# A change to a kernel

A Trainium2 kernel in raw Bass. Each change is traced through the code before it is run; then its result is given, and at the end why.

## The inputs

The reference program's inputs, by name, type and shape:

~~~text
x: float32 [3125, 64]
src: int32 [53125]
dst: int32 [53125]
edge_attr_32: float32 [53125, 32]
L0_gnn_W_f: float32 [160, 64]
L0_gnn_b_f: float32 [64]
L0_gnn_W_s: float32 [160, 64]
L0_gnn_b_s: float32 [64]
L0_gnn_gamma: float32 [64]
L0_gnn_beta: float32 [64]
L1_gnn_W: float32 [11, 64, 64]
L1_gnn_bias: float32 [64]
~~~

## The kernel

This version passes the check below. Parts that the changes do not touch are left out, as marked.

~~~python
from contextlib import ExitStack
import concourse.bass as bass
from concourse import mybir
ALU = mybir.AluOpType
ACT = mybir.ActivationFunctionType
F32 = mybir.dt.float32
BF16 = mybir.dt.bfloat16
F16 = mybir.dt.float16
I32 = mybir.dt.int32
U32 = mybir.dt.uint32
AX = mybir.AxisListType.X
N, F, E, EF = 3125, 64, 53125, 32
NB, BN = 25, 125
F2 = 2 * F
ET = 128
NT = 416
QUADS = NT // 4
HALF = 4
BODIES = QUADS // (2 * HALF)
CT = 18
CAP = CT * ET
SLOTS = NB * CAP
# ... lines 23 to 35 stand in the diff
    def __init__(self, eng, sem, base=0):
        self.eng, self.sem, self.base, self.n = eng, sem, base, 0
    def __call__(self, ins):
        ins.then_inc(self.sem, 1)
        self.n += 1
        self.eng.wait_ge(self.sem, self.base + self.n)
# ... lines 42 to 91 stand in the diff
        def sb(name, shape, dt):
            return ctx.enter_context(nc.sbuf_tensor(name, shape, dt))
        w = OSN // 2
        onehot = big[:, 0:w].bitcast(BF16)
        before_in_tile = big[:, w:2 * w].bitcast(BF16)
        tile_total = big[:, 2 * w:3 * w].bitcast(BF16)
        keep = big[:, 3 * w:4 * w].bitcast(BF16)
        before = big[:, 4 * w:4 * w + OSN]
# ... lines 100 to 144 left out
        groups = [(b, min(4, NB - b)) for b in range(0, NB, 4)]
        with nc.Block() as block:
# ... lines 147 to 254 left out
            def _(a):
                a.wait_ge(var_ready, 1)
                a.activation(var[:, :], var[:, :], ACT.Sqrt).then_inc(sd_ready, 1)
                for i, (c, n) in enumerate(chunks):
                    a.wait_ge(ranks_mm, i + 1)
                    a.copy(before_in_tile[:, c:c + n], bank[2 + i % 2][:, 0:n]).then_inc(evac_tile, 1)
                for i, (b, nb) in enumerate(groups):
                    a.wait_ge(h0t_mm, i + 1)
                    a.copy(h0t[0:F, b * BN:(b + nb) * BN], bank[i % 2][0:F, 0:nb * BN]).then_inc(h0t_ready, 1)
                for i, (b, nb) in enumerate(groups):
                    a.wait_ge(q_mm, i + 1)
                    if i >= 2:
                        a.wait_ge(tab_q[i % 2], 16 * (i // 2))
                    a.copy(q_out[:, i % 2, 0:nb * F2], bank[4 + i % 2][0:BN, 0:nb * F2]).then_inc(q_copied, 1)
            @block.tensor
            def _(pe):
# ... lines 271 to 280 left out
                for i, (b, nb) in enumerate(groups):
                    if i >= 2:
                        pe.wait_ge(h0t_ready, i - 1)
                    for k in range(nb):
                        ins = pe.transpose(bank[i % 2][0:F, k * BN:(k + 1) * BN], h0[:, (b + k) * F:(b + k + 1) * F],
                                           ident[0:BN, 0:BN])
                    ins.then_inc(h0t_mm, 1)
                pe.wait_ge(h0t_ready, len(groups))
                pe.wait_ge(evac_total, len(chunks))
                pe.wait_ge(weights, 16 * 15)
                for i, (b, nb) in enumerate(groups):
# ... lines 292 to 294 left out
                    for k in range(nb):
                        stat = h0t[:, (b + k) * BN:(b + k + 1) * BN]
                        ins = pe.matmul(bank[i % 2][0:BN, k * F2:(k + 1) * F2], stat, w_pq[:, 0:F2],
                                        start=True, stop=True)
                    ins.then_inc(p_mm, 1)
                    for k in range(nb):
                        stat = h0t[:, (b + k) * BN:(b + k + 1) * BN]
                        ins = pe.matmul(bank[4 + i % 2][0:BN, k * F2:(k + 1) * F2], stat, w_pq[:, F2:2 * F2],
                                        start=True, stop=True)
                    ins.then_inc(q_mm, 1)
                    if i == 1:
                        pe.wait_ge(rmax_ready, 1)
                        pe.transpose(bank[6][0:1, 0:128], row_max[:, :], ident[:, :]).then_inc(rmax_t, 1)
def layer_norm(v, step, x3, h3, s3, mean, var, var_ready, sd_ready):
# ... lines 309 to 311 left out
    step(v.tensor_tensor(h3, x3, mean[:, :].unsqueeze(2).to_broadcast(shape), ALU.subtract))
    step(v.tensor_tensor(s3, h3, h3, ALU.mult))
    step(v.tensor_reduce(var[:, :], s3, AX, ALU.add))
    v.tensor_scalar(var[:, :], var[:, :], 1.0 / F, EPS, ALU.mult, ALU.add).then_inc(var_ready, 1)
    v.wait_ge(sd_ready, 1)
# ... lines 317 to 333 stand in the diff
        attr = sb("attr", [128, 2, HALF * ET], F32)
        idx = sb("idx", [128, 2, 2, 4 * HALF], I32)
# ... lines 336 to 341 stand in the diff
        uses = 2 * BODIES
# ... lines 343 to 348 stand in the diff
                        sp.dma_start(table[b * CAP:(b + 1) * CAP, :].rearrange("(p j) w -> p (j w)", p=128)[
                            :, g * G * RW:(g + 1) * G * RW], blank[:, :]).then_inc(s["f_blank"], 16)
                with sp.Fori(0, BODIES) as i:
                    for h in range(2):
                        sp.wait_ge(s["f_attr_used"][h], r * BODIES + i)
                        sp.dma_start(attr[:, h, :], t["attr"][:, bass.ds((i * 2 + h) * (HALF * ET), HALF * ET)]
                                     ).then_inc(s["f_attr"][h], 16)
            @block.tensor
            def _(pe):
                with pe.Fori(0, BODIES) as i:
                    for h in range(2):
                        use = (r * BODIES + i) * 2 + h
                        pe.wait_ge(s["f_attr"][h], (r * BODIES + i) * 16 + 16)
                        for b in range(HALF):
                            pe.wait_ge(s["f_sum_free"], use * HALF + b + 1)
                            ins = pe.matmul(bank[b][:, :], attr[:, h, b * ET:(b + 1) * ET], we_quad[:, :],
                                            start=True, stop=True)
                            ins.then_inc(s["f_attr_mm"], 1)
                        pe.wait_ge(s["f_attr_mm"], use * HALF + HALF)
                        pe.sem_inc(s["f_attr_used"][h], 1)
            @block.vector
            def _(v):
# ... lines 371 to 376 stand in the diff
                    step(v.tensor_scalar(tmp[:, :], tmp[:, :], MAGIC, MAGIC, ALU.add, ALU.subtract))
                    step(v.scalar_tensor_tensor(out=where[:, :], in0=tmp[:, :], scalar=-float(ET), in1=rank[:, :],
                                                op0=ALU.mult, op1=ALU.add))
                    step(v.scalar_tensor_tensor(out=where[:, :], in0=where[:, :], scalar=float(CT), in1=tmp[:, :],
                                                op0=ALU.mult, op1=ALU.add))
# ... lines 382 to 388 left out
                v.sem_inc(s["f_sum_free"], HALF * 1)
                with v.Fori(0, BODIES) as i:
                    for h in range(2):
# ... lines 392 to 394 left out
                        v.tensor_copy(idx[:, h, 1, :], slot_i[:, bass.ds(col, 4 * HALF)]).then_inc(s["f_idx"], 1)
                        for b in range(HALF):
# ... lines 397 to 399 left out
                            v.wait_ge(s["f_attr_mm"], use * HALF + b + 1)
                            ins = v.tensor_tensor(rec[:, b, :, 0:F2], bank[b][:, :].rearrange("p (q f) -> p q f", f=F2),
                                                  q_rows[:, b, :, :], ALU.add)
                            ins.then_inc(s["f_sum_free"], 1)
            @block.gpsimd
            def _(pool):
                hold(pool, s["f_passed"], s["f_blank"], (r + 1) * (16 * NB * NG))
                with pool.Fori(0, BODIES) as i:
                    for h in range(2):
# ... lines 409 to 418 left out
                        for b in range(HALF):
                            hold(pool, s["f_passed"], s["f_sum_free"], use * HALF + b + 1 + HALF)
                            for q in range(4):
                                k = 4 * b + q
                                pool.indirect_dma_start(
                                    table, bass.IndirectOffsetOnAxis(ap=idx[:, h, 1, k:k + 1].bitcast(U32), axis=0),
                                    rec[:, b, q, :], None, bounds_check=SLOTS - 1, oob_is_err=False
# ... lines 426 to 579 stand in the diff
                    for j in range(G):
# ... lines 581 to 633 stand in the diff
        def sb(name, shape, dt):
            return ctx.enter_context(nc.sbuf_tensor(name, shape, dt))
        x1 = sb("x1", [BN, NB * F], F32)
        h = sb("h", [BN, NB * F], F32)
        y = [sb(f"y{i}", [BN, NB, F2], F16) for i in range(2)]
        w_hop = sb("w_hop", [F, (HOPS + 1) * F], F32)
# ... lines 640 to 642 left out
        spread = sb("spread", [BN, F], F32)
# ... lines 644 to 646 left out
        ht = sb("ht", [F, 2, 4 * BN], F32)
        agg = sb("agg", [BN, 4 * F], F32)
        scaled = sb("scaled", [BN, 4 * F], F32)
        loaded, dv, act_s, pe_s = sem("h_loaded"), sem("h_dve"), sem("h_act"), sem("h_pe")
# ... lines 651 to 658 left out
        def over_nodes(v, step, data, result, k):
            v.sem_inc(stat_in, 1)
# ... lines 661 to 667 left out
        groups = [(b, min(4, NB - b)) for b in range(0, NB, 4)]
        with nc.Block() as block:
            @block.sync
            def _(sp):
                sp.dma_start(x1[:, :], t["x"]).then_inc(loaded, 16)
                sp.dma_start(h[:, :], h0_dram).then_inc(loaded, 16)
                sp.dma_start(w_hop[:, :], t["w_hop"]).then_inc(weights, 16)
            @block.tensor
            def _(pe):
                for k, data in ((1, message), (2, h)):
                    pe.wait_ge(stat_in, k)
                    for i in range(4):
                        n = min(CH, NB * F - i * CH)
                        ins = pe.matmul(bank[i][0:BN, 0:n], ones[0:BN, 0:BN], data[:, i * CH:i * CH + n],
                                        start=True, stop=True)
                    ins.then_inc(stat_mm, 1)
            @block.scalar
            def _(a):
                a.wait_ge(var_ready, 1)
                a.activation(spread[:, :], spread[:, :], ACT.Sqrt)
                a.activation(dinv[:, :], dinv[:, :], ACT.Sqrt).then_inc(sd_ready, 1)
                a.wait_ge(var_ready, 2)
                a.activation(var[:, :], var[:, :], ACT.Sqrt).then_inc(sd_ready, 1)
            @block.vector
            def _(v):
# ... lines 693 to 716 left out
                v.tensor_scalar(var[:, :], var[:, :], 1.0 / F, EPS, ALU.mult, ALU.add).then_inc(var_ready, 1)
# ... lines 718 to 729 left out
                step(v.tensor_copy(y[0][:, :, 0:F], m3))
                step(v.tensor_tensor(y[0][:, :, F:F2], m3, y[0][:, :, 0:F], ALU.subtract))
                step(v.tensor_scalar(down[:, :], down[:, :], 0.5, None, ALU.mult))
        y_ready, hop_mm, turned, ht_copied, out_mm = (sem(n) for n in ("y_ready", "hop_mm", "turned", "ht_copied", "out_mm"))
        h_order = sem("h_order")
        final = sem("final")
        acc_bank, hop_bank, turn_bank = bank[0:4], bank[4:7], bank[7]
        NGR = len(groups)
        PAIR = 2
# ... lines 739 to 778 stand in the diff
                    for i, (b, nb) in enumerate(groups):
                        a.wait_ge(turned, k * NGR + i + 1)
                        a.wait_ge(out_mm, k * NGR + i)
                        a.copy(ht[:, 0, 0:nb * BN], turn_bank[0:F, 0:nb * BN]).then_inc(ht_copied, 1)
                copies(0)
                with a.Fori(0, HOPS) as k:
                    copies(k + 1)
            @block.vector
            def _(v):
                per = NGR * 6 + 2
                v.sem_inc(y_ready, NGR)
                with v.Fori(0, HOPS // PAIR) as kk:
                    for p in range(PAIR):
                        k = kk * PAIR + p
                        step = Order(v, h_order, k * per)
                        nxt = y[1 - p]
                        for i, (b, nb) in enumerate(groups):
                            v.wait_ge(y_ready, (k + 1) * NGR + i)
                            v.wait_ge(hop_mm, k * NGR + i + 1)
                            ps = hop_bank[i % 3][0:BN, 0:nb * F2].rearrange("p (q f) -> p q f", f=F2)
                            ag = agg[:, 0:nb * F].rearrange("p (q f) -> p q f", f=F)
                            sc = scaled[:, 0:nb * F].rearrange("p (q f) -> p q f", f=F)
                            shape = [BN, nb, F]
                            step(v.tensor_copy(sc, ps[:, :, F:F2]))
                            step(v.tensor_tensor(ag, ps[:, :, 0:F], sc, ALU.add))
                            step(v.tensor_tensor(ag, ag, up[:, b:b + nb].unsqueeze(2).to_broadcast(shape), ALU.mult))
                            v.wait_ge(turned, k * NGR + i + 1)
                            step(v.tensor_tensor(h3[:, b:b + nb, :], ag, h3[:, b:b + nb, :], ALU.subtract))
# ... lines 807 to 809 left out
                            v.tensor_tensor(nxt[:, b:b + nb, F:F2], sc, nxt[:, b:b + nb, 0:F],
                                            ALU.subtract).then_inc(y_ready, 1)
                        v.wait_ge(y_ready, (k + 2) * NGR)
# ... lines 813 to 815 left out
                v.wait_ge(out_mm, (HOPS + 1) * NGR)
                step(v.tensor_tensor(x3, x3, consts[:, 2 * F:3 * F].unsqueeze(1).to_broadcast(full), ALU.add))
                for i in range(4):
                    n = min(CH, NB * F - i * CH)
                    ins = v.tensor_tensor(x1[:, i * CH:i * CH + n], x1[:, i * CH:i * CH + n], bank[i][0:BN, 0:n], ALU.add)
                ins.then_inc(final, 1)
            @block.sync
            def _(sp):
                sp.wait_ge(final, 1)
                sp.dma_start(out, x1[:, :]).then_inc(stored, 16)
                sp.wait_ge(stored, 16)
def kernel(x, src, dst, edge_attr_32, L0_gnn_W_f, L0_gnn_b_f, L0_gnn_W_s, L0_gnn_b_s, L0_gnn_gamma, L0_gnn_beta,
# ... lines 828 to 840 left out
    consts = np.concatenate([np.asarray(L0_gnn_gamma), np.asarray(L0_gnn_beta), np.asarray(L1_gnn_bias)])
# ... lines 842 to 844 left out
        "dst": tiles(dst, 0),
# ... lines 846 to 861 left out
~~~

## The check

Each version is built for the chip and then run in the instruction-level simulator with its race detector on. The run must end, and the outputs must be finite and agree with the reference within bounds. A version can fail by a data race, a semaphore race, a deadlock, NaN or inf, wrong values, a read of memory that it has not written, or a refusal by the build. The simulator fills memory that was never written with NaN and refuses most reads of bytes that still belong to an earlier tile.

## Change 1, to the kernel above

~~~diff
--- before.py
+++ after.py
@@ -23,13 +23,14 @@
 G = 6
 NG = CT // G
 RW = F2 + 2
-WB = 4
+WB = 3
 WIN = WB * BN
 HP = 3 * F + 1
 HOPS = 10
 MAGIC = 12582912.0
 FAR = 1.0e6
 EPS = 1e-5
+EXP_AND_LOG = 6
 CH = 512
 OSN = NB * NT
 class Order:
@@ -42,50 +43,50 @@
 def hold(eng, passed, sem, value):
     eng.wait_ge(sem, value)
     eng.sem_inc(passed, 1)
+class Memory:
+    pass
 def program(nc, t, out):
+    m = Memory()
     with ExitStack() as top:
-        def sem(name):
-            return top.enter_context(nc.semaphore(name))
         def dram(name, shape, dt):
             return nc.dram_tensor(name, shape, dt).ap()
         def sbuf(ctx, name, shape, dt):
             return ctx.enter_context(nc.sbuf_tensor(name, shape, dt))
-        qtab = dram("qtab", [N, F2], F32)
-        ptab = dram("ptab", [NB, BN, 3 * F2], BF16)
-        h0_dram = dram("h0_dram", [BN, NB * F], F32)
-        table = dram("table", [SLOTS, RW], F32)
-        bank = [top.enter_context(nc.psum_tensor(f"bank{i}", [128, CH], F32)) for i in range(8)]
+        m.qtab = dram("qtab", [N, F2], F32)
+        m.ptab = dram("ptab", [NB, BN, 3 * F2], BF16)
+        m.h0_dram = dram("h0_dram", [BN, NB * F], F32)
+        m.table = dram("table", [SLOTS, RW], F32)
+        m.bank = [top.enter_context(nc.psum_tensor(f"bank{i}", [128, CH], F32)) for i in range(8)]
         counts_words = (NB * N + 1) // 2
-        big = sbuf(top, "big", [128, counts_words], F32)
-        counts = big[0:BN, :].bitcast(F16)[:, 0:NB * N]
-        ident = sbuf(top, "ident", [128, 128], F32)
-        ones = sbuf(top, "ones", [128, 128], F32)
-        deg = sbuf(top, "deg", [BN, NB], F32)
-        message = sbuf(top, "message", [BN, NB * F], F32)
-        consts = sbuf(top, "consts", [BN, 3 * F], F32)
+        m.big = sbuf(top, "big", [128, counts_words], F32)
+        m.counts = m.big[0:BN, :].bitcast(F16)[:, 0:NB * N]
+        m.ident = sbuf(top, "ident", [128, 128], F32)
+        m.ones = sbuf(top, "ones", [128, 128], F32)
+        m.deg = sbuf(top, "deg", [BN, NB], F32)
+        m.message = sbuf(top, "message", [BN, NB * F], F32)
+        m.consts = sbuf(top, "consts", [BN, 3 * F], F32)
         with ExitStack() as edges:
-            ident16 = sbuf(edges, "ident16", [128, 128], F16)
-            iota16 = sbuf(edges, "iota16", [128, CH], F16)
-            src_dst = sbuf(edges, "src_dst", [128, NT, 2], F32)
-            dst_i = sbuf(edges, "dst_i", [128, NT], I32)
-            blk = sbuf(edges, "blk", [128, NT], F32)
-            rank = sbuf(edges, "rank", [128, NT], F32)
-            slot_i = sbuf(edges, "slot_i", [128, NT], I32)
-            rounds_i = sbuf(edges, "rounds_i", [1, 1], I32)
-            we_quad = sbuf(edges, "we_quad", [128, 4 * F2], F32)
-            prelude(nc, top, t, locals())
-            rounds = nc.values_load(rounds_i[0:1, 0:1], min_val=1, max_val=(E + CAP - 1) // CAP)
+            m.ident16 = sbuf(edges, "ident16", [128, 128], F16)
+            m.iota16 = sbuf(edges, "iota16", [128, CH], F16)
+            m.src_dst = sbuf(edges, "src_dst", [128, NT, 2], F32)
+            m.dst_i = sbuf(edges, "dst_i", [128, NT], I32)
+            m.blk = sbuf(edges, "blk", [128, NT], F32)
+            m.rank = sbuf(edges, "rank", [128, NT], F32)
+            m.rounds_i = sbuf(edges, "rounds_i", [1, 1], I32)
+            m.we_quad = sbuf(edges, "we_quad", [128, 4 * F2], F32)
+            prelude(nc, top, t, m)
+            rounds = nc.values_load(m.rounds_i[0:1, 0:1], min_val=1, max_val=(E + CAP - 1) // CAP)
             sems = edge_semaphores(top, nc)
             with nc.Fori(0, rounds) as r:
-                first_pass(nc, t, r, sems, locals())
-                second_pass(nc, r, sems, locals())
-        hops(nc, top, t, out, locals())
+                first_pass(nc, t, r, sems, m)
+                second_pass(nc, r, sems, m)
+        hops(nc, top, t, out, m)
 def prelude(nc, top, t, m):
-    big, bank, ident, ones = m["big"], m["bank"], m["ident"], m["ones"]
-    ident16, iota16, src_dst, dst_i = m["ident16"], m["iota16"], m["src_dst"], m["dst_i"]
-    blk, rank, rounds_i, we_quad = m["blk"], m["rank"], m["rounds_i"], m["we_quad"]
-    message, consts, deg = m["message"], m["consts"], m["deg"]
-    qtab, ptab, h0_dram = m["qtab"], m["ptab"], m["h0_dram"]
+    big, bank, ident, ones = m.big, m.bank, m.ident, m.ones
+    ident16, iota16, src_dst, dst_i = m.ident16, m.iota16, m.src_dst, m.dst_i
+    blk, rank, rounds_i, we_quad = m.blk, m.rank, m.rounds_i, m.we_quad
+    message, consts, deg = m.message, m.consts, m.deg
+    qtab, ptab, h0_dram = m.qtab, m.ptab, m.h0_dram
     with ExitStack() as ctx:
         def sem(name):
             return ctx.enter_context(nc.semaphore(name))
@@ -317,17 +318,17 @@
     step(v.reciprocal(var[:, :], var[:, :]))
     step(v.tensor_tensor(h3, h3, var[:, :].unsqueeze(2).to_broadcast(shape), ALU.mult))
 def edge_semaphores(top, nc):
-    names = """f_passed f_slots f_blank f_idx f_attr_mm f_sum_free f_rec_ready f_order s_order s_group s_src_hot s_base s_base_mm
-    s_dst_hot s_ot_mm s_ot s_p_mm s_pre s_abs s_exp s_log s_h s_h1 s_r s_h2 s_parts s_msg_mm s_msg_free s_cnt_mm
-    s_cnt_free s_zero""".split()
+    names = """f_passed f_slots f_blank f_idx f_attr_mm f_sum_free f_rec_ready f_order f_zero f_zeroed s_clip s_passed s_order
+    s_used s_hot_free s_src_hot s_base s_base_mm s_dst_hot s_ot_mm s_ot s_p_mm s_pre s_neg s_exp s_log s_gate_log
+    s_gate s_h s_h1 s_r s_h2 s_parts s_msg_mm s_msg_free s_cnt_mm s_cnt_free""".split()
     s = {n: top.enter_context(nc.semaphore(n)) for n in names}
     for n, k in (("f_attr", 2), ("f_attr_used", 2), ("f_gathered", HALF), ("f_scattered", HALF), ("s_loaded", NG)):
         s[n] = [top.enter_context(nc.semaphore(f"{n}{i}")) for i in range(k)]
     return s
 def first_pass(nc, t, r, s, m):
-    bank, table, qtab = m["bank"], m["table"], m["qtab"]
-    src_dst, dst_i, slot_i, blk, rank = m["src_dst"], m["dst_i"], m["slot_i"], m["blk"], m["rank"]
-    we_quad, counts = m["we_quad"], m["counts"]
+    bank, table, qtab = m.bank, m.table, m.qtab
+    src_dst, dst_i, blk, rank = m.src_dst, m.dst_i, m.blk, m.rank
+    we_quad, counts = m.we_quad, m.counts
     with ExitStack() as ctx:
         def sb(name, shape, dt):
             return ctx.enter_context(nc.sbuf_tensor(name, shape, dt))
@@ -336,6 +337,8 @@
         q_rows = sb("q_rows", [128, HALF, 4, F2], F32)
         rec = sb("rec", [128, HALF, 4, RW], F32)
         where = sb("where", [128, NT], F32)
+        slot_i = sb("slot_i", [128, NT], I32)
+        zero = sb("zero", [BN, N // 5], F16)
         tmp = sb("tmp", [128, NT], F32)
         tmp2 = sb("tmp2", [128, NT], F32)
         blank = sb("blank", [128, G * RW], F32)
@@ -343,6 +346,11 @@
         with nc.Block() as block:
             @block.sync
             def _(sp):
+                with sp.If(r < 1):
+                    sp.wait_ge(s["f_zero"], 1)
+                    for d in range(NB):
+                        sp.dma_start(counts[:, d * N:(d + 1) * N].rearrange("p (a n) -> p a n", a=5),
+                                     zero[:, :].unsqueeze(1).to_broadcast([BN, 5, N // 5])).then_inc(s["f_zeroed"], 16)
                 sp.wait_ge(s["f_slots"], r + 1)
                 for b in range(NB):
                     for g in range(NG):
@@ -371,6 +379,7 @@
                 if True:
                     step = Order(v, s["f_order"], r * 11)
                     step(v.memset(blank[:, :], 0.0))
+                    v.memset(zero[:, :], 0.0).then_inc(s["f_zero"], 1)
                     v.memset(blank[:, :].rearrange("p (g w) -> p g w", w=RW)[:, :, F2:F2 + 1], -1.0
                              ).then_inc(s["f_slots"], 1)
                     step(v.tensor_scalar(tmp[:, :], rank[:, :], 1.0 / ET, 0.5 / ET - 0.5, ALU.mult, ALU.add))
@@ -426,154 +435,209 @@
                                 ).then_inc(s["f_scattered"][b], 16)
                 for b in range(HALF):
                     hold(pool, s["f_passed"], s["f_scattered"][b], (r + 1) * (64 * uses))
+                hold(pool, s["f_passed"], s["f_zeroed"], 16 * NB)
+                with pool.If(r < 1):
+                    pool.sem_inc(s["s_cnt_free"], 3)
+                    pool.sem_inc(s["s_used"], NG)
+                    pool.sem_inc(s["s_hot_free"], NG)
 def second_pass(nc, r, s, m):
-    bank, table, ptab, counts = m["bank"], m["table"], m["ptab"], m["counts"]
-    ident16, iota16, ones, message, deg = m["ident16"], m["iota16"], m["ones"], m["message"], m["deg"]
+    bank, table, ptab, counts = m.bank, m.table, m.ptab, m.counts
+    ident16, iota16, ones, message, deg = m.ident16, m.iota16, m.ones, m.message, m.deg
     with ExitStack() as ctx:
         def sb(name, shape, dt):
             return ctx.enter_context(nc.sbuf_tensor(name, shape, dt))
         rec = sb("rec2", [128, NG, G, RW], F32)
         p_blk = sb("p_blk", [BN, NG, 3 * F2], BF16)
         src_hot = sb("src_hot", [128, NG, G, 128], F16)
-        dst_hot = sb("dst_hot", [128, G, WIN], F16)
+        dst_hot = sb("dst_hot", [128, 2, G // 2, WIN + 1], F16)
         src_hot_t = sb("src_hot_t", [BN, G * ET], F16)
-        absv = sb("absv", [128, G, F], F32)
-        expg = sb("expg", [128, G, F], F32)
-        exps = sb("exps", [128, G, F], F32)
+        neg = sb("neg", [128, G, F2], F32)
+        gate = sb("gate", [128, G, F], F32)
         hval = sb("hval", [128, G, F], F32)
-        parts = sb("parts", [128, G, HP + 1], BF16)
+        parts = sb("parts", [128, NG, G, HP + 1], BF16)
         base_f = sb("base_f", [1, NG, G], F32)
         base_n = sb("base_n", [1, NG, G], F32)
         base_i = sb("base_i", [1, NG, G], I32)
-        dst_rel = sb("dst_rel", [128, G], F32)
-        p_bank = bank[0:2]
-        ot_bank, msg_bank, base_bank = bank[2], bank[3], bank[4]
-        cnt_bank = bank[5:8]
-        def fold(ap):
-            return ap.rearrange("p (a j) f -> p a j f", a=2)
+        dst_rel = sb("dst_rel", [128, NG, G], F32)
+        p_bank, ot_bank, msg_bank, base_bank, cnt_bank = bank[0:2], bank[2], bank[3], bank[4], bank[5:8]
+        H = G // 2
+        LAST = NB - 1
+        def group(b, g):
+            return (r * NB + b) * NG + g
+        def run(eng, opening, turn, closing):
+            opening()
+            for g in range(NG):
+                turn(0, g, (0, g - 1) if g else None, (0, g + 1) if g + 1 < NG else (1, 0))
+            with eng.Fori(1, LAST) as b:
+                for g in range(NG):
+                    turn(b, g, (b, g - 1) if g else (b - 1, NG - 1), (b, g + 1) if g + 1 < NG else (b + 1, 0))
+            for g in range(NG):
+                turn(LAST, g, (LAST, g - 1) if g else (LAST - 1, NG - 1), (LAST, g + 1) if g + 1 < NG else None)
+            closing()
         with nc.Block() as block:
             @block.sync
             def _(sp):
                 with sp.Fori(0, NB) as b:
                     for g in range(NG):
-                        n = (r * NB + b) * NG + g
-                        sp.wait_ge(s["s_group"], n + 1)
+                        sp.wait_ge(s["s_used"], group(b, g) + 1)
                         rows = table[bass.ds(b * CAP, CAP), :].rearrange("(p j) w -> p j w", p=128)
                         sp.dma_start(rec[:, g, :, :], rows[:, g * G:(g + 1) * G, :]).then_inc(s["s_loaded"][g], 16)
                         sp.dma_start(p_blk[:, g, :], ptab[bass.ds(b, 1), :, :].rearrange("o p f -> (o p) f")
                                      ).then_inc(s["s_loaded"][g], 16)
             @block.vector
             def _(v):
+                per_group, per_sums = 4, 3
+                per_block = NG * per_group + per_sums
+                per_round = NB * per_block
+                def steps(b, g):
+                    late = per_sums if g == 0 and not (isinstance(b, int) and b == 0) else 0
+                    return r * per_round + b * per_block + (per_group + g * per_group - late)
                 def hots(order, b, g):
-                    step = order
-                    n = (r * NB + b) * NG + g
+                    n = group(b, g)
                     v.wait_ge(s["s_loaded"][g], (r * NB + b) * 32 + 32)
+                    v.wait_ge(s["s_hot_free"], n + 1)
                     for j in range(G):
                         ins = v.tensor_scalar(src_hot[:, g, j, 0:BN], iota16[:, 0:BN], rec[:, g, j, F2:F2 + 1], None,
                                               ALU.is_equal)
                     ins.then_inc(s["s_src_hot"], 1)
-                    step(v.tensor_scalar(base_f[:, g, :], rec[0:1, g, :, F2 + 1], 1.0 / BN, 0.5 / BN - 0.5,
-                                         ALU.mult, ALU.add))
-                    step(v.tensor_scalar(base_f[:, g, :], base_f[:, g, :], MAGIC, MAGIC, ALU.add, ALU.subtract))
-                    step(v.tensor_scalar(base_f[:, g, :], base_f[:, g, :], float(NB - WB), None, ALU.min))
+                    order(v.tensor_scalar(base_f[:, g, :], rec[0:1, g, :, F2 + 1], 1.0 / BN, 0.5 / BN - 0.5,
+                                          ALU.mult, ALU.add))
+                    order(v.tensor_scalar(base_f[:, g, :], base_f[:, g, :], MAGIC, MAGIC, ALU.add, ALU.subtract))
+                    order(v.tensor_scalar(base_f[:, g, :], base_f[:, g, :], float(NB - WB), None, ALU.min))
                     v.tensor_scalar(base_i[:, g, :], base_f[:, g, :], float(N), None, ALU.mult)
                     v.tensor_scalar(base_n[:, g, :], base_f[:, g, :], float(BN), None, ALU.mult).then_inc(s["s_base"], 1)
-                def dst_hots(order, b, g):
-                    step = order
-                    n = (r * NB + b) * NG + g
-                    v.wait_ge(s["s_base_mm"], n + 1)
-                    step(v.tensor_tensor(dst_rel[:, :], rec[:, g, :, F2 + 1], base_bank[:, 0:G], ALU.subtract))
-                    v.wait_ge(s["s_cnt_mm"], n * G)
-                    for j in range(G):
-                        ins = v.tensor_scalar(dst_hot[:, j, 0:WIN], iota16[:, 0:WIN], dst_rel[:, j:j + 1], None,
-                                              ALU.is_equal)
+                def targets(order, b, g):
+                    v.wait_ge(s["s_base_mm"], group(b, g) + 1)
+                    order(v.tensor_tensor(dst_rel[:, g, :], rec[:, g, :, F2 + 1], base_bank[:, 0:G], ALU.subtract))
+                def dst_hots(b, g, half, before):
+                    if before is not None:
+                        v.wait_ge(s["s_cnt_mm"], group(*before) * G + (half + 1) * H)
+                    for j in range(half * H, (half + 1) * H):
+                        ins = v.tensor_scalar(dst_hot[:, half, j % H, 0:WIN], iota16[:, 0:WIN], dst_rel[:, g, j:j + 1],
+                                              None, ALU.is_equal)
                     ins.then_inc(s["s_dst_hot"], 1)
                 def pre(b, g):
-                    n = (r * NB + b) * NG + g
+                    n = group(b, g)
                     v.wait_ge(s["s_p_mm"], n + 1)
-                    cur = fold(rec[:, g, :, 0:F2])
                     for a in range(2):
-                        ins = v.tensor_tensor(cur[:, a, :, :], cur[:, a, :, :],
-                                              p_bank[a][:, 0:3 * F2].rearrange("p (j f) -> p j f", f=F2), ALU.add)
-                    ins.then_inc(s["s_pre"], 1)
-                    v.wait_ge(s["s_pre"], n + 1)
-                    v.tensor_scalar(rec[:, g, :, 0:F], rec[:, g, :, 0:F], -80.0, None, ALU.max)
-                    v.scalar_tensor_tensor(out=absv[:, :, :], in0=rec[:, g, :, F:F2], scalar=-1.0, in1=rec[:, g, :, F:F2],
-                                           op0=ALU.mult, op1=ALU.min).then_inc(s["s_abs"], 1)
-                def add_counts(b, g):
-                    n = (r * NB + b) * NG + g
-                    c3 = counts.rearrange("p (d c) -> p d c", c=N)
-                    for j in range(G):
+                        cur = rec[:, g, a * H:(a + 1) * H, 0:F2]
+                        v.tensor_tensor(cur, cur, p_bank[a][:, 0:H * F2].rearrange("p (j f) -> p j f", f=F2), ALU.add
+                                        ).then_inc(s["s_pre"], 1)
+                    v.wait_ge(s["s_pre"], n * 2 + 2)
+                    v.wait_ge(s["s_used"], n + NG)
+                    z = rec[:, g, :, 0:F2]
+                    v.scalar_tensor_tensor(out=neg[:, :, :], in0=z, scalar=-1.0, in1=z, op0=ALU.mult,
+                                           op1=ALU.min).then_inc(s["s_neg"], 1)
+                def add_counts(b, g, half):
+                    n = group(b, g)
+                    for j in range(half * H, (half + 1) * H):
                         off = v.value_load(base_i[0:1, g, j:j + 1], min_val=0, max_val=(NB - WB) * N)
                         v.wait_ge(s["s_cnt_mm"], n * G + j + 1)
-                        v.wait_ge(s["s_cnt_free"], 3 + n * G + j)
+                        v.wait_ge(s["s_cnt_free"], n * G + j + 3)
                         win = counts[:, bass.ds(off + b * BN, (WB - 1) * N + BN)]
                         dst = bass.AP(win.tensor, win.offset, [win.ap[0], [N, WB], [1, BN]])
                         v.tensor_tensor(dst, dst, cnt_bank[j % 3][0:BN, 0:WIN].rearrange("p (d c) -> p d c", c=BN),
                                         ALU.add).then_inc(s["s_cnt_free"], 1)
-                def gate(order, b, g):
-                    step = order
-                    n = (r * NB + b) * NG + g
-                    v.wait_ge(s["s_log"], n + 1)
-                    v.tensor_scalar(expg[:, :, :], expg[:, :, :], 1.0, None, ALU.add)
-                    step(v.scalar_tensor_tensor(out=hval[:, :, :], in0=rec[:, g, :, F:F2], scalar=0.0,
-                                                in1=absv[:, :, :], op0=ALU.max, op1=ALU.add))
-                    step(v.reciprocal(expg[:, :, :], expg[:, :, :]))
-                    step(v.tensor_tensor(hval[:, :, :], hval[:, :, :], expg[:, :, :], ALU.mult))
-                    v.wait_ge(s["s_msg_mm"], n)
-                    step(v.tensor_copy(parts[:, :, 0:F], hval[:, :, :]))
-                    step(v.tensor_tensor(hval[:, :, :], hval[:, :, :], parts[:, :, 0:F], ALU.subtract))
-                    step(v.tensor_copy(parts[:, :, F:2 * F], hval[:, :, :]))
-                    v.tensor_tensor(parts[:, :, 2 * F:3 * F], hval[:, :, :], parts[:, :, F:2 * F],
-                                    ALU.subtract).then_inc(s["s_parts"], 1)
                 def add_message(order, b):
-                    step = order
-                    v.wait_ge(s["s_msg_mm"], (r * NB + b) * NG + NG)
+                    v.wait_ge(s["s_msg_mm"], group(b, NG))
                     dst = message[:, bass.ds(b * F, F)]
-                    step(v.tensor_tensor(dst, dst, msg_bank[0:BN, 0:F], ALU.add))
-                    step(v.tensor_tensor(dst, dst, msg_bank[0:BN, F:2 * F], ALU.add))
-                    step(v.tensor_tensor(dst, dst, msg_bank[0:BN, 2 * F:3 * F], ALU.add))
-                    v.tensor_tensor(deg[:, bass.ds(b, 1)], deg[:, bass.ds(b, 1)], msg_bank[0:BN, 3 * F:HP],
-                                    ALU.add).then_inc(s["s_msg_free"], 1)
-                steps = NG * (3 + 1 + 6) + 3
-                v.memset(parts[:, :, 3 * F:HP], 1.0)
-                with nc.vector.If(r < 1):
-                    for d in range(0, NB, 5):
-                        ins = v.memset(counts[:, d * N:(d + 5) * N], 0.0)
-                    ins.then_inc(s["s_zero"], 1)
-                    v.sem_inc(s["s_cnt_free"], 3)
-                    v.sem_inc(s["s_group"], NG)
-                with v.Fori(0, NB) as b:
-                    order = Order(v, s["s_order"], (r * NB + b) * steps)
-                    hots(order, b, 0)
-                    dst_hots(order, b, 0)
-                    for g in range(NG):
-                        pre(b, g)
-                        if g + 1 < NG:
-                            hots(order, b, g + 1)
-                        add_counts(b, g)
-                        if g + 1 < NG:
-                            dst_hots(order, b, g + 1)
-                        gate(order, b, g)
-                    add_message(order, b)
-                    assert order.n == steps
+                    for k in range(3):
+                        order(v.tensor_tensor(dst, dst, msg_bank[0:BN, k * F:(k + 1) * F], ALU.add))
+                    v.tensor_tensor(deg[:, bass.ds(b, 1)], deg[:, bass.ds(b, 1)], msg_bank[0:BN, 3 * F:HP], ALU.add
+                                    ).then_inc(s["s_msg_free"], 1)
+                def turn(b, g, before, after):
+                    order = Order(v, s["s_order"], steps(b, g))
+                    pre(b, g)
+                    if after:
+                        hots(order, *after)
+                    add_counts(b, g, 0)
+                    if after:
+                        targets(order, *after)
+                        dst_hots(*after, 0, (b, g))
+                    if g == 0 and not (isinstance(b, int) and b == 0):
+                        add_message(order, b - 1)
+                    add_counts(b, g, 1)
+                    if after:
+                        dst_hots(*after, 1, (b, g))
+                def opening():
+                    order = Order(v, s["s_order"], r * per_round)
+                    hots(order, 0, 0)
+                    targets(order, 0, 0)
+                    for half in range(2):
+                        dst_hots(0, 0, half, None)
+                def closing():
+                    add_message(Order(v, s["s_order"], r * per_round + per_round - per_sums), LAST)
+                v.memset(parts[:, :, :, 3 * F:HP], 1.0)
+                run(v, opening, turn, closing)
+            @block.gpsimd
+            def _(pool):
+                def last_part(b, g):
+                    hold(pool, s["s_passed"], s["s_h2"], group(b, g) + 1)
+                    pool.tensor_tensor(parts[:, g, :, 2 * F:3 * F], hval[:, :, :], parts[:, g, :, F:2 * F],
+                                       ALU.subtract).then_inc(s["s_parts"], 1)
+                def rest(b, g):
+                    hold(pool, s["s_passed"], s["s_h1"], group(b, g) + 1)
+                    pool.tensor_tensor(hval[:, :, :], hval[:, :, :], parts[:, g, :, 0:F],
+                                       ALU.subtract).then_inc(s["s_r"], 1)
+                def turn(b, g, before, after):
+                    n = group(b, g)
+                    if before:
+                        rest(*before)
+                    hold(pool, s["s_passed"], s["s_neg"], n + 1)
+                    zg, zs = rec[:, g, :, 0:F], rec[:, g, :, F:F2]
+                    pool.tensor_scalar(zg, zg, 0.0, None, ALU.min).then_inc(s["s_clip"], 1)
+                    pool.tensor_scalar(zs, zs, 0.0, None, ALU.max).then_inc(s["s_clip"], 1)
+                    hold(pool, s["s_passed"], s["s_clip"], n * 2 + 2)
+                    hold(pool, s["s_passed"], s["s_log"], n + 1)
+                    hold(pool, s["s_passed"], s["s_h"], n)
+                    pool.tensor_tensor(gate[:, :, :], zg, neg[:, :, 0:F], ALU.subtract).then_inc(s["s_gate_log"], 1)
+                    if before:
+                        last_part(*before)
+                        hold(pool, s["s_passed"], s["s_parts"], n)
+                    pool.tensor_tensor(hval[:, :, :], zs, neg[:, :, F:F2], ALU.add).then_inc(s["s_used"], 1)
+                    hold(pool, s["s_passed"], s["s_gate"], n + 1)
+                    hold(pool, s["s_passed"], s["s_used"], n + 1 + NG)
+                    pool.tensor_tensor(hval[:, :, :], hval[:, :, :], gate[:, :, :], ALU.mult).then_inc(s["s_h"], 1)
+                def closing():
+                    rest(LAST, NG - 1)
+                    last_part(LAST, NG - 1)
+                run(pool, lambda: None, turn, closing)
             @block.scalar
             def _(a):
-                with a.Fori(0, NB) as b:
-                    for g in range(NG):
-                        n = (r * NB + b) * NG + g
-                        a.wait_ge(s["s_ot_mm"], n + 1)
-                        a.wait_ge(s["s_p_mm"], n)
-                        a.copy(src_hot_t[:, :], ot_bank[:, :].bitcast(F16)[0:BN, 0:G * ET]).then_inc(s["s_ot"], 1)
-                        a.wait_ge(s["s_abs"], n + 1)
-                        a.activation(expg[:, :, :], rec[:, g, :, 0:F], ACT.Exp, scale=-1.0)
-                        a.activation(exps[:, :, :], absv[:, :, :], ACT.Exp).then_inc(s["s_exp"], 1)
-                        a.wait_ge(s["s_exp"], n + 1)
-                        a.activation(absv[:, :, :], exps[:, :, :], ACT.Ln, bias=1.0).then_inc(s["s_log"], 1)
+                def transposed(b, g):
+                    n = group(b, g)
+                    a.wait_ge(s["s_ot_mm"], n + 1)
+                    a.wait_ge(s["s_p_mm"], n)
+                    a.copy(src_hot_t[:, :], ot_bank[:, :].bitcast(F16)[0:BN, 0:G * ET]).then_inc(s["s_ot"], 1)
+                def first_part(b, g):
+                    a.wait_ge(s["s_h"], group(b, g) + 1)
+                    a.copy(parts[:, g, :, 0:F], hval[:, :, :]).then_inc(s["s_h1"], 1)
+                def second_part(b, g):
+                    a.wait_ge(s["s_r"], group(b, g) + 1)
+                    a.copy(parts[:, g, :, F:2 * F], hval[:, :, :]).then_inc(s["s_h2"], 1)
+                def turn(b, g, before, after):
+                    n = group(b, g)
+                    if before:
+                        first_part(*before)
+                    a.wait_ge(s["s_neg"], n + 1)
+                    a.activation(neg[:, :, :], neg[:, :, :], ACT.Exp).then_inc(s["s_exp"], 1)
+                    a.wait_ge(s["s_exp"], n + 1)
+                    a.activation(neg[:, :, :], neg[:, :, :], ACT.Ln, bias=1.0).then_inc(s["s_log"], 1)
+                    if before:
+                        second_part(*before)
+                    if after:
+                        transposed(*after)
+                    a.wait_ge(s["s_gate_log"], n + 1)
+                    a.activation(gate[:, :, :], gate[:, :, :], ACT.Exp).then_inc(s["s_gate"], 1)
+                def closing():
+                    first_part(LAST, NG - 1)
+                    second_part(LAST, NG - 1)
+                load_exp_and_log(nc)
+                run(a, lambda: transposed(0, 0), turn, closing)
             @block.tensor
             def _(pe):
-                def turn(b, g):
-                    n = (r * NB + b) * NG + g
+                def spread(b, g):
+                    n = group(b, g)
                     pe.wait_ge(s["s_src_hot"], n + 1)
                     pe.wait_ge(s["s_ot"], n)
                     ot = ot_bank[:, :].bitcast(F16)
@@ -581,53 +645,58 @@
                         ins = pe.transpose(ot[0:BN, j * ET:(j + 1) * ET], src_hot[:, g, j, 0:BN], ident16[:, :])
                     ins.then_inc(s["s_ot_mm"], 1)
                     pe.wait_ge(s["s_base"], n + 1)
-                    pe.wait_ge(s["s_dst_hot"], n)
+                    pe.wait_ge(s["s_dst_hot"], n * 2)
                     pe.matmul(base_bank[:, 0:G], ones[0:1, :], base_n[:, g, :], start=True,
                               stop=True).then_inc(s["s_base_mm"], 1)
                 def gather(b, g):
-                    n = (r * NB + b) * NG + g
+                    n = group(b, g)
                     pe.wait_ge(s["s_ot"], n + 1)
-                    pe.wait_ge(s["s_pre"], n)
+                    pe.wait_ge(s["s_pre"], n * 2)
                     for j in range(G):
                         for k in range(3):
-                            ins = pe.matmul(p_bank[j // 3][:, (j % 3) * F2:(j % 3 + 1) * F2],
+                            ins = pe.matmul(p_bank[j // H][:, (j % H) * F2:(j % H + 1) * F2],
                                             src_hot_t[:, j * ET:(j + 1) * ET], p_blk[:, g, k * F2:(k + 1) * F2],
                                             start=(k == 0), stop=(k == 2))
                     ins.then_inc(s["s_p_mm"], 1)
                 def count(b, g):
-                    n = (r * NB + b) * NG + g
-                    pe.wait_ge(s["s_dst_hot"], n + 1)
+                    n = group(b, g)
                     for j in range(G):
+                        if j % H == 0:
+                            pe.wait_ge(s["s_dst_hot"], n * 2 + j // H + 1)
                         pe.wait_ge(s["s_cnt_free"], n * G + j + 1)
                         for d in range(WB):
                             ins = pe.matmul(cnt_bank[j % 3][0:BN, d * BN:(d + 1) * BN],
-                                            dst_hot[:, j, d * BN:(d + 1) * BN], src_hot[:, g, j, 0:BN],
+                                            dst_hot[:, j // H, j % H, d * BN:(d + 1) * BN], src_hot[:, g, j, 0:BN],
                                             start=True, stop=True)
                         ins.then_inc(s["s_cnt_mm"], 1)
                 def sums(b, g):
-                    n = (r * NB + b) * NG + g
-                    pe.wait_ge(s["s_parts"], n + 1)
+                    pe.wait_ge(s["s_parts"], group(b, g) + 1)
                     if g == 0:
                         pe.wait_ge(s["s_msg_free"], r * NB + b)
                     for j in range(G):
-                        ins = pe.matmul(msg_bank[0:BN, 0:HP], src_hot[:, g, j, 0:BN], parts[:, j, 0:HP],
+                        ins = pe.matmul(msg_bank[0:BN, 0:HP], src_hot[:, g, j, 0:BN], parts[:, g, j, 0:HP],
                                         start=(g == 0 and j == 0), stop=(g == NG - 1 and j == G - 1))
                     ins.then_inc(s["s_msg_mm"], 1)
-                    pe.wait_ge(s["s_msg_mm"], n + 1)
-                    pe.sem_inc(s["s_group"], 1)
-                with pe.Fori(0, NB) as b:
-                    turn(b, 0)
-                    gather(b, 0)
-                    for g in range(NG):
-                        if g + 1 < NG:
-                            turn(b, g + 1)
-                        count(b, g)
-                        if g + 1 < NG:
-                            gather(b, g + 1)
-                        sums(b, g)
+                    pe.wait_ge(s["s_msg_mm"], group(b, g) + 1)
+                    pe.sem_inc(s["s_hot_free"], 1)
+                def turn(b, g, before, after):
+                    if after:
+                        spread(*after)
+                    count(b, g)
+                    if after:
+                        gather(*after)
+                    if before:
+                        sums(*before)
+                def opening():
+                    spread(0, 0)
+                    gather(0, 0)
+                run(pe, opening, turn, lambda: sums(LAST, NG - 1))
+def load_exp_and_log(nc):
+    nc.scalar.add_instruction(mybir.InstLoadActFuncSet(
+        name=nc.get_next_instruction_name(), engine=mybir.EngineType.Activation, act_func_set_id=EXP_AND_LOG, ins=[], outs=[]))
 def hops(nc, top, t, out, m):
-    bank, counts, ident, ones = m["bank"], m["counts"], m["ident"], m["ones"]
-    message, deg, consts, h0_dram = m["message"], m["deg"], m["consts"], m["h0_dram"]
+    bank, counts, ident, ones = m.bank, m.counts, m.ident, m.ones
+    message, deg, consts, h0_dram = m.message, m.deg, m.consts, m.h0_dram
     with ExitStack() as ctx:
         def sem(name):
             return ctx.enter_context(nc.semaphore(name))
@@ -739,40 +808,46 @@
         with nc.Block() as block:
             @block.tensor
             def _(pe):
-                def project(k, first, wcol):
-                    base = k * NGR
+                def turn_around(k, i, b, nb):
+                    n = k * NGR + i
+                    hold(pe, pe_s, y_ready, n + 1)
+                    hold(pe, pe_s, out_mm, n)
+                    hold(pe, pe_s, ht_copied, n)
+                    for q in range(nb):
+                        ins = pe.transpose(turn_bank[0:F, q * BN:(q + 1) * BN],
+                                           h[:, (b + q) * F:(b + q + 1) * F], ident[0:BN, 0:BN])
+                    ins.then_inc(turned, 1)
+                def project(k, i, b, nb, first):
+                    hold(pe, pe_s, ht_copied, k * NGR + i + 1)
+                    for q in range(nb):
+                        c = b + q
+                        ins = pe.matmul(acc_bank[c // 8][0:BN, (c % 8) * F:(c % 8 + 1) * F],
+                                        ht[:, 0, q * BN:(q + 1) * BN], w_hop[:, bass.ds(k * F, F)],
+                                        start=(first and c % 8 == 0), stop=False, skip_group_check=True)
+                    ins.then_inc(out_mm, 1)
+                def hop(k, parity, first):
                     for i, (b, nb) in enumerate(groups):
-                        hold(pe, pe_s, y_ready, base + i + 1)
-                        hold(pe, pe_s, ht_copied, base + i)
-                        for q in range(nb):
-                            ins = pe.transpose(turn_bank[0:F, q * BN:(q + 1) * BN],
-                                               h[:, (b + q) * F:(b + q + 1) * F], ident[0:BN, 0:BN])
-                        ins.then_inc(turned, 1)
-                        hold(pe, pe_s, ht_copied, base + i + 1)
-                        for q in range(nb):
-                            blkn = b + q
-                            ins = pe.matmul(acc_bank[blkn // 8][0:BN, (blkn % 8) * F:(blkn % 8 + 1) * F],
-                                            ht[:, 0, q * BN:(q + 1) * BN], w_hop[:, wcol],
-                                            start=(first and blkn % 8 == 0), stop=False, skip_group_check=True)
-                        ins.then_inc(out_mm, 1)
-                def hop(k, parity):
-                    base = k * NGR
-                    for i, (b, nb) in enumerate(groups):
-                        pe.wait_ge(y_ready, base + i + NGR - 2)
+                        turn_around(k, i, b, nb)
+                        pe.wait_ge(y_ready, (k + 1) * NGR + i - 2)
                         for q in range(nb):
                             for d in range(NB):
-                                if i == 0 and q == 0 and d % 4 == 0:
-                                    pe.wait_ge(y_ready, base + d // 4 + 1)
+                                if i == 0 and q == 0 and d in starts:
+                                    pe.wait_ge(y_ready, k * NGR + starts[d] + 1)
                                 ins = pe.matmul(hop_bank[i % 3][0:BN, q * F2:(q + 1) * F2],
                                                 counts[:, d * N + (b + q) * BN:d * N + (b + q + 1) * BN],
                                                 y[parity][:, d, :], start=(d == 0), stop=(d == NB - 1))
+                            if q == 0:
+                                project(k, i, b, nb, first)
                         ins.then_inc(hop_mm, 1)
-                project(0, True, slice(0, F))
-                with pe.Fori(0, HOPS // PAIR) as kk:
+                starts = {b: i for i, (b, nb) in enumerate(groups)}
+                for p in range(PAIR):
+                    hop(p, p, p == 0)
+                with pe.Fori(1, HOPS // PAIR) as kk:
                     for p in range(PAIR):
-                        k = kk * PAIR + p
-                        hop(k, p)
-                        project(k + 1, False, bass.ds((k + 1) * F, F))
+                        hop(kk * PAIR + p, p, False)
+                for i, (b, nb) in enumerate(groups):
+                    turn_around(HOPS, i, b, nb)
+                    project(HOPS, i, b, nb, False)
             @block.scalar
             def _(a):
                 def copies(k):
~~~

### Trace

1. Hunks in order.
- Constants: `WB` 4→3, `EXP_AND_LOG = 6`.
- `Memory` replaces `locals()`.
- Edge semaphores: new names, including `f_zero`, `f_zeroed`, `s_used`, `s_hot_free`, `s_neg`, `s_gate`.
- First pass: `slot_i` moves in, `zero` is added, SP zeroes `counts` by 25 DMAs, and Pool seeds three semaphores.
- Second pass: software pipeline over (b, g); elementwise work moves to Pool and ACT; `dst_hot` splits into halves; `parts` is per group.
- `load_exp_and_log` is added.
- Hops: `project` is split into `turn_around` and `project`, both folded into `hop`; banks 0–7, `y_ready`, `turned`, `ht_copied`, `out_mm`, `hop_mm`.

2. Names. Every `m.` name read by `prelude`, `first_pass`, `second_pass` and `hops` in the printed unpackings is assigned in `program`. `slot_i` is read only in the first pass in the printed lines. Nothing is missing there.

3. Space, second pass, bytes per partition. Top level: 156252+512+512+100+6400+768 = 164544. Edges: 256+1024+3328+4·1664 would count `slot_i`, which has moved; with `dst_i`, `blk`, `rank` it is 256+1024+3328+4992+4+2048 = 11652. Second pass: 9360+2304+4608+4512+1536+3072+1536+1536+6984+216+72 = 35736. The sum is 211932 against about 208 KiB. Padding to 32 bytes adds about 200, so it fits. The first pass sums to 208086.

4. Window of 3 blocks. `base_f` is capped at 22, so the furthest `counts` column is 22·3125 + 24·125 + 2·3125 + 125 = 78125, exactly the end. A bank holds 375 fp32, 1500 bytes. Whether 128 edges always stay in 3 blocks depends on the input order, which the printed lines do not show; no finding is drawn.

5. Zeroing. `v.memset(zero[:, :], 0.0).then_inc(s["f_zero"], 1)`, SP waits 1, then 25 DMAs of 5·625 columns. Pool holds `f_zeroed` at 400 before the first pass ends. All 25 increments are needed for 400, so no partial count can pass it.

6. Order counts on Vector. Opening ends at 4. Turns (0,0), (0,1), (0,2) start at 4, 8, 12. Turn (1,0): 15+4−3 = 16, which matches; it makes 4+3 and ends at 23, and turn (1,1) starts at 15+8 = 23. Turn (24,2) starts at 372 and adds none; closing starts at 375−3 = 372. Consistent.

7. Could a group's buffers be refilled early? Load n waits `s_used` ≥ n+1 with 3 seeded, so groups up to n−3 are finished with `rec`. `hots(n)` needs `s_hot_free` ≥ n+1, so `sums(n-3)` is over before `src_hot` slot g is rewritten, and through pre, neg and `s_h` also before `parts` slot g is. `pre(n)` waits `s_used` ≥ n+3, so Pool has read `neg` of n−1. `hval` for n is written after `hold(pool, s["s_passed"], s["s_parts"], n)`. Each closes.

8. Deadlock in the pipeline? Vector in turn (1,0), n=3, waits in `add_message` for `s_msg_mm` ≥ 3. PE must pass count(3): j=5 needs `s_cnt_free` ≥ 24, that is 21 adds beyond the seed, which `add_counts(..., 0)` has given. gather(4) needs ACT's copy, which needs `spread(4)` with `s_dst_hot` ≥ 8, given in the turn before. `sums(2)` needs `s_parts` 3 from Pool's turn 3, after `s_neg` 4. No cycle.

9. Operands of Pool: all SBUF (`rec`, `neg`, `gate`, `hval`, `parts`); Pool has no PSUM operand, as the Trainium skill's PSUM page requires. The `counts` read-modify-writes are serialised by `s_cnt_free` ≥ 6n+j+3. For the table load, the Trainium skill does not say which set id 6 names.

10. Hops. NGR = 7, so bank use by group is hop_bank 0,1,2,0,1,2,0. `y_ready` starts at 7; Vector adds one per group, so group j of hop k is finished at 7(k+1)+j+1. PE guards reuse with `pe.wait_ge(y_ready, (k + 1) * NGR + i - 2)`. For i=3, k=0 this is 8: group 0 is finished, and bank 0 is free. For i=6 it is 11: group 3 is finished. Inside one hop the guard is exact.

11. Does it hold across hops? At k=1, i=0 the value is 12, meaning group 4 of hop 0. But hop_bank[0] was last written by group 6 of hop 0, finished only at 14. For i=1 the value 13 covers group 4, its last user of hop_bank[1]; for i=2, 14 covers group 5. Only i=0 is short.

12. Does another wait close it? Formerly `project(k + 1, ...)` ran between hops with `hold(pe, pe_s, y_ready, base + i + 1)` for all seven groups, reaching 14 before hop 1. Now `turn_around(1, 0)` holds `y_ready` ≥ 8, `out_mm` ≥ 7 and `ht_copied` ≥ 7; the latter two are PE and ACT work, not Vector's PSUM reads. The first matmul, d=0, waits `starts[0]`: 7+0+1 = 8. The 14 comes only at d=24 (`starts[24]` = 6), after matmuls d=0 to 23 have written bank 4. `project` for this group comes later still.

13. The reader at that time: Vector, hop 0, group 6, after `hop_mm` ≥ 7, runs `step(v.tensor_copy(sc, ps[:, :, F:F2]))` and the add reading `ps[:, :, 0:F]` from hop_bank[0], columns 0–127. PE's d=0, q=0 matmul writes the same 125 partitions and columns 0–127. PE goes on from group 6 after four transposes, with nothing tied to group 6's reads. These two accesses are unordered. The Trainium skill's PSUM page states that a TensorE write and a VectorE read in one bank and quadrant collide, and the hardware does not arbitrate.

14. Other places in hops. `h` is updated after `turned` ≥ 7k+i+1, so the transpose has read it. `turn_bank` waits `ht_copied` n, and `ht` is rewritten after `out_mm`. `y[1 - p]` is written after `hop_mm` of the current hop, so the older hop's PE reads are over.

15. Weighing. Build, space and the second pass hold in the printed lines. The missing order on hop_bank[0] recurs at every hop from the second on, and no printed wait covers it. The forecast is a data race on that PSUM bank between PE's first hop matmul and Vector's group 6 reads; wrong values would only be its consequence.

Verdict before the run: it fails with a data race (chance of passing: 6 in 100).

### Result

The version failed with a data race.

~~~text
PsumBankConflict: PSUM bank conflict (core 0): DVE READ(bank4) and the earlier PE WRITE(bank4) both use PSUM bank 4, partitions 0-31, and nothing orders them: the earlier instruction is PE instruction #4601 and engine DVE is only synchronized with PE instructions through #4579.
Prior Instruction I-5380 :  PE Matmult wait:S[y_ready]>=12 out=[dt.float32@bank4_set:[[512, 125], [1, 128]]] in=[dt.float16@y1_set+2048:[[3200, 125], [1, 128]], dt.float16@big_set+50000:[[78126, 125], [1, 125]]] start_tensor_calc=False stop_tensor_calc=False tile_size=(128, 128) tile_position=(0, 0) 
Current Instruction I-8047 : DVE TensorCopy wait:S[hop_mm]>=R[DVE_tmp_8044] out=[dt.float32@scaled_set:[[256, 125], [1, 64]]] in=[dt.float32@bank4_set+64:[[512, 125], [1, 64]]]  update:S[h_order]++1
~~~

## Trying a fix

Steps 10 to 13 found this: bank4 is `hop_bank[0]`. The PE write with `y_ready>=12` has offset 50000, so it is d=16 of hop 1; the DVE copy is hop 0's group 6. The guard for i=0 must reach `(k + 1) * NGR`, here 14.

~~~diff
--- before.py
+++ after.py
@@ -829,5 +829,5 @@
                     for i, (b, nb) in enumerate(groups):
                         turn_around(k, i, b, nb)
-                        pe.wait_ge(y_ready, (k + 1) * NGR + i - 2)
+                        pe.wait_ge(y_ready, (k + 1) * NGR + max(i - 2, 0))
                         for q in range(nb):
                             for d in range(NB):
~~~

For i=0 PE now waits for all seven groups of the previous hop, so group 6 has read bank 4. For i=1 the new count was already reached at d=24 of group 0, and later groups keep their exact guards. Hop 0 finds the seed of 7. Vector needs only `turned` and `hop_mm` increments issued earlier, so no cycle arises. No space changes. A hidden later race or wrong values remain the small risk. Chance of passing: 90 in 100.

The patched version passed the check.

The run confirms that group 0's wait for `(k + 1) * NGR` removes the race; the patched version was not run on a chip. It cures the fault: group 0's matmuls for d=0 to 23 no longer run before Vector has finished group 6, an overlap that was not safe while both groups use `hop_bank[0]`. "later groups keep their exact guards" is false for i=2: its unchanged wait is 14 at k=1, while its bank's last reader, group 5, is finished at 13.

## Why change 1 failed

A PSUM bank that rotates over groups may be written again only after its last reader, across the trip boundary too. In the passing kernel the holds of `project(k + 1, ...)` between hops gave that order; the change moved them into the next hop. The Trainium skill's PSUM page says such a write and read at the same time collide without arbitration and the reader mostly gets wrong data, so a chip is exposed too (not run).

The trace in hindsight. Steps 11 to 13 decided it, and they hold: the value 12 against the needed 14, the old `project` holds that had reached 14, and group 6's read as the other party. The matmul at d=16 lies inside the range d=0 to 23 given in step 12. Step 4 left the input order open and step 9 the set id 6; the patched version keeps both and passes, so neither makes this check fail; which set id 6 names stays open. Step 2 leaned partly on unpackings, since some function bodies are left out.

To carry over. When work between two loop trips is moved into the next trip, list the semaphore values its waits reached. Then check rotating PSUM banks across the trip boundary, especially where the group count (7) is not a multiple of the bank count (3).
